# A change to a kernel

A Trainium2 kernel in raw Bass. Each change is traced through the code before it is run; then its result is given, and at the end why.

## The inputs

The reference program's inputs, by name, type and shape:

~~~text
x: float32 [6250, 256]
src: int32 [100000]
dst: int32 [100000]
edge_type_16: int32 [100000]
L0_gnn_relvectors: float32 [16, 256]
L0_gnn_w_ih: float32 [768, 256]
L0_gnn_w_hh: float32 [768, 256]
L0_gnn_b_ih: float32 [768]
L0_gnn_b_hh: float32 [768]
L0_ffn_sW1: float32 [256, 256]
L0_ffn_sb1: float32 [256]
L0_ffn_sW2: float32 [256, 128]
L0_ffn_sb2: float32 [128]
L0_ffn_sW3: float32 [128, 256]
L0_ffn_sb3: float32 [256]
L0_ffn_eW1: float32 [4, 256, 128]
L0_ffn_eb1: float32 [4, 128]
L0_ffn_eW2: float32 [4, 128, 64]
L0_ffn_eb2: float32 [4, 64]
L0_ffn_eW3: float32 [4, 64, 256]
L0_ffn_eb3: float32 [4, 256]
L0_ffn_gW: float32 [256, 4]
L0_ffn_gb: float32 [4]
L1_gnn_W: float32 [256, 256]
L1_gnn_b: float32 [256]
L1_ffn_Wr: float32 [256, 8]
L1_ffn_br: float32 [8]
L1_ffn_ln_g: float32 [8, 256]
L1_ffn_ln_b: float32 [8, 256]
L1_ffn_W1: float32 [8, 256, 1024]
L1_ffn_b1: float32 [8, 1024]
L1_ffn_W2: float32 [8, 1024, 256]
L1_ffn_b2: float32 [8, 256]
~~~

## The kernel

This version passes the check below. Parts that the changes do not touch are left out, as marked.

~~~python
from contextlib import ExitStack
import concourse.bass as bass
# ... lines 3 to 8 stand in the diff
AX = mybir.AxisListType.X
ds = bass.ds
P = 128
N = 6250
D = 256
C = D // P
NE = 100000
RELS = 16
NT = (N + P - 1) // P
NPAD = NT * P
GW = 4
GROUPS = NT // GW
W = GW * P
EP, EJ = 112, 7
CHUNKS = EP * EJ
U = 4
M = 4
MH = 8
KCOLS = CHUNKS + U
PARTS = 3
BIG = float(1 << 20)
EPS = 1e-5
H = 1024
HC = H // P
E0 = 4
E1 = 8
TT = 256
SUB = TT // P
CAP = NPAD + TT
RW = D + 1
CREDIT = 1
LOOP = "the loop's bounds and the edge windows keep it inside"
def program(nc, a, out):
    assert NT == GROUPS * GW + 1 and EP * EJ * P >= NE
    def narrow(value, low, high):
        return nc.s_assert_within(value, low, high, skip_runtime_bounds_check_because=LOOP)
    with ExitStack() as ctx:
        def sem(name):
            return ctx.enter_context(nc.semaphore(name))
        def sb(name, shape, dt, where=None):
            return (where or ctx).enter_context(nc.sbuf_tensor(name, shape, dt))
        bank = [ctx.enter_context(nc.psum_tensor(f"bank{i}", [P, 512], F32)) for i in range(8)]
        table1 = nc.dram_tensor("table1", (NPAD, PARTS * D), BF16).ap()
        table2 = nc.dram_tensor("table2", (NPAD, PARTS * D), BF16).ap()
        routed = nc.dram_tensor("routed", (E1 * CAP, RW), F32).ap()
        results = nc.dram_tensor("results", (2 * NPAD + TT, D), F32).ap()
# ... lines 55 to 57 left out
        ones = sb("ones", [P, P], F32)
        eps = sb("eps", [P, 1], F32)
        zeros = sb("zeros", [P, W], F32)
        inv_deg = sb("inv_deg", [P, NT], F32)
        row_wt = sb("row_wt", [P, NT * 2], F32)
        place = sb("place", [P, NT * 2], I32)
        filler = sb("filler", [P, SUB, RW], F32)
        lists = sb("lists", [1, 3 * E1 + 1], I32)
        ts_idx = sb("ts_idx", [P, GW, E1], F32)
        def x_cols(first, count):
            return x_res[:, ds(first * D, count * D)]
# ... lines 69 to 71 left out
        srcT = sb("srcT", [P, KCOLS], I32, graph)
        windows = sb("windows", [1, 3 * NT], I32, graph)
        rounds = sb("rounds", [1, NT + 1], I32, graph)
        early = sb("early", [1, NT], I32, graph)
        tbase = sb("tbase", [P, NT], F32, graph)
        iota_row = sb("iota_row", [P, P], BF16, graph)
        zlhs = zeros[:, 0:P // 2].bitcast(BF16)
        zrhs = zeros[:, 0:2 * D // 2].bitcast(BF16)
# ... lines 80 to 82 left out
        idx = sb("idx", [P, M * U], I32, graph)
# ... lines 84 to 100 left out
        def settled(eng):
            eng.sem_inc(waits_passed, 1)
        class Chain:
            def __init__(self, eng, name, per):
                self.eng, self.sem, self.per = eng, sem(name), per
            def begin(self, round_):
                base = round_ * self.per
                self.base, self.n = base if isinstance(base, int) else self.eng.snap(base), 0
            def link(self, instruction):
                self.n += 1
                instruction.then_inc(self.sem, 1)
                self.eng.wait_ge(self.sem, self.base + self.n)
            def end(self):
                assert self.n <= self.per, self.n
                if self.n < self.per:
                    self.eng.sem_inc(self.sem, self.per - self.n)
        def first_window(g):
            return 0 if isinstance(g, int) and g == 0 else g * GW - (GW - 1)
        def ln_stats(dve, chain, var_ready, std_ready, g, w, w0):
            settled(dve)
# ... lines 121 to 123 left out
            settled(dve)
# ... lines 125 to 129 left out
        def ln_apply(w0, w):
            for i in range(w):
                last = nc.vector.tensor_scalar(h4[:, i, :], x_cols(w0 + i, 1), mean_var[:, i, 0:1],
                                               rstd[:, i:i + 1], ALU.subtract, ALU.mult)
            return last
        def ln_sqrt(act, var_ready, std_ready, g, w):
            act.wait_ge(var_ready, g + 1)
            nc.scalar.activation(stdev[:, 0:w], mean_var[:, 0:w, 1], ACT.Sqrt,
                                 bias=eps[:, 0:1]).then_inc(std_ready, 1)
# ... lines 139 to 166 left out
        edge_i = [sb(f"edge_i{n}", [P, EJ * P], I32, setup) for n in range(3)]
        edge_f = [sb(f"edge_f{n}", [P, EJ * P], F32, setup) for n in range(3)]
        iw = [sb(f"iw{n}", [P, n_], I32, setup) for n, n_ in enumerate((P, NT, NT * EJ, EJ, GW * E1))]
# ... lines 170 to 177 left out
        coli = sb("coli", [64, 2], I32, setup)
# ... lines 179 to 202 left out
        with nc.Block() as block:
            @block.sync
            def _(sp):
# ... lines 206 to 210 left out
                for n, name in enumerate(("dst", "src", "edge_type_16")):
# ... lines 212 to 218 left out
                sp.sem_inc(s_left, CREDIT)
                def store(g, w):
                    sp.wait_ge(s_lo, CREDIT + 2 * g + (2 if w > 1 else 1))
                    sp.dma_start(table1[ds(g * W, w * P), :].rearrange("(t p) d -> p t d", p=P),
                                 part[:, 0:w, :]).then_inc(s_out, 16)
                    sp.wait_ge(s_out, 16 * g + 16)
                    sp.sem_inc(s_left, 1)
                with sp.Fori(0, GROUPS) as g:
                    store(g, GW)
                store(GROUPS, 1)
            @block.gpsimd
            def _(pool):
# ... lines 231 to 236 left out
                nc.gpsimd.memset(filler[:, :, :], 0.0).then_inc(filler_clear, 1)
                pool.wait_ge(filler_clear, 1)
                nc.gpsimd.iota(filler[:, :, D:RW].bitcast(I32), pattern=[[1, SUB], [1, 1]], base=2 * NPAD,
                               channel_multiplier=SUB)
                nc.gpsimd.memset(ident[:, :], 0.0).then_inc(consts_ready, 1)
                nc.gpsimd.memset(ones[:, :], 1.0).then_inc(consts_ready, 1)
                nc.gpsimd.memset(zeros[:, :], 0.0).then_inc(consts_ready, 1)
# ... lines 244 to 247 left out
                nc.gpsimd.affine_select(out=ustrict[:, :], in_=ones[:, :], compare_op=ALU.is_gt, fill=0.0,
                                        base=0, pattern=[[1, P]], channel_multiplier=-1).then_inc(consts_ready, 1)
            @block.scalar
            def _(act):
                n = 0
                def load(dst, src):
                    nonlocal n
                    n += 1
                    act.dma_start(dst, src, allow_slow_non_contiguous=True).then_inc(loads_done, 16)
# ... lines 257 to 280 left out
                weights["loads"] = n
                def group(g, w):
                    ln_sqrt(act, s_var, s_std, g, w)
                    for half in range((w + 1) // 2):
# ... lines 285 to 287 left out
                        act.wait_ge(s_left, g + CREDIT)
                        nc.scalar.activation(part[:, lo:lo + k, 0:D], h4[:, lo:lo + k, :],
                                             ACT.Copy).then_inc(s_hi, 1)
                    for half in range((w + 1) // 2):
# ... lines 292 to 294 left out
                        nc.scalar.activation(part[:, lo:lo + k, D:2 * D], rest[:, half, 0:k, :],
                                             ACT.Copy).then_inc(s_mid, 1)
                    for half in range((w + 1) // 2):
# ... lines 298 to 300 left out
                        nc.scalar.activation(part[:, lo:lo + k, 2 * D:3 * D], rest[:, half, 0:k, :],
                                             ACT.Copy).then_inc(s_lo, 1)
                act.wait_ge(consts_ready, 4)
                act.sem_inc(s_mid, CREDIT)
                act.sem_inc(s_lo, CREDIT)
                with act.Fori(0, GROUPS) as g:
# ... lines 307 to 310 left out
            def _(dve):
                chain = Chain(dve, "setup_chain", 64)
                chain.begin(0)
# ... lines 314 to 325 left out
                nc.vector.tensor_scalar(kmb[:, :], iw[3][:, :], BIG, None, ALU.subtract)
# ... lines 327 to 338 left out
                low = bmm[0:EP, 1, :].unsqueeze(1).to_broadcast([EP, NT, EJ])
                nc.vector.tensor_tensor(ov[0:EP], top, wlow[0:EP], ALU.is_ge)
                chain.link(nc.vector.scalar_tensor_tensor(ov2[0:EP], wlow[0:EP], float(P), low, ALU.add, ALU.is_gt))
# ... lines 342 to 348 left out
                for n in range(3):
                    dst = (dstT, srcT, typeT)[n]
                    view = dst[:, 0:CHUNKS].rearrange("p (k j) -> p j k", j=EJ)
# ... lines 352 to 362 left out
                chain.link(nc.vector.tensor_scalar(col[0:NT, 4:5], col[0:NT, 2:3], 1.0, None, ALU.subtract))
                chain.link(nc.vector.tensor_tensor(col[0:NT, 5:6], col[0:NT, 3:4], col[0:NT, 4:5], ALU.min))
                chain.link(nc.vector.tensor_tensor(col[0:NT, 6:7], col[0:NT, 2:3], col[0:NT, 5:6], ALU.subtract))
# ... lines 366 to 382 left out
                for n, (dst, blocks) in enumerate(((wihT, 6), (whhT, 6), (gcnT, 2))):
                    for c in range(C):
                        for j0 in range(0, blocks, 4):
# ... lines 386 to 388 left out
                            nc.vector.tensor_copy(dst[:, c, j0 * P:(j0 + k) * P],
                                                  bank[(turned - 1) % 6][:, 0:k * P]).then_inc(raw_copied, 1)
                dve.wait_ge(loads_done, 16 * weights["loads"])
                chain.link(nc.vector.tensor_tensor(brz[:, :], bih[:, 0:4], bhh[:, 0:4], ALU.add))
                chain.end()
                chain = Chain(dve, "table1_chain", 4)
                dve.wait_ge(x_loaded, 16)
                dve.wait_ge(x_tail_loaded, 16)
                def group(g, w):
                    chain.begin(g)
                    ln_stats(dve, chain, s_var, s_std, g, w, g * GW)
                    nc.vector.tensor_copy(ln_mean[:, ds(g * GW, w)], mean_var[:, 0:w, 0])
                    nc.vector.tensor_copy(ln_rstd[:, ds(g * GW, w)], rstd[:, 0:w])
                    dve.wait_ge(s_mid, CREDIT + 2 * g)
                    ln_apply(g * GW, w).then_inc(s_h, 1)
                    dve.wait_ge(s_h, g + 1)
                    for half in range((w + 1) // 2):
                        k, lo = min(2, w - 2 * half), 2 * half
                        dve.wait_ge(s_hi, 2 * g + half + 1)
                        dve.wait_ge(s_lo, CREDIT + 2 * g)
                        nc.vector.tensor_tensor(rest[:, half, 0:k, :], h4[:, lo:lo + k, :],
                                                part[:, lo:lo + k, 0:D], ALU.subtract).then_inc(s_r1, 1)
                    for half in range((w + 1) // 2):
                        k, lo = min(2, w - 2 * half), 2 * half
                        dve.wait_ge(s_mid, CREDIT + 2 * g + half + 1)
                        nc.vector.tensor_tensor(rest[:, half, 0:k, :], rest[:, half, 0:k, :],
                                                part[:, lo:lo + k, D:2 * D], ALU.subtract).then_inc(s_r2, 1)
# ... lines 416 to 420 left out
            def _(pe):
# ... lines 422 to 441 left out
                pe.wait_ge(loads_done, 16 * weights["loads"])
# ... lines 443 to 466 left out
        def window_values(eng, t):
            first = eng.value_load(windows[0:1, ds(t, 1)], min_val=0, max_val=CHUNKS - 1)
# ... lines 469 to 473 left out
        def sp_indices(sp, q):
            def block_indices(n, k):
                slot = ring(sp, n, M)
                sp.wait_ge(q.rows_ready, n + 1)
                sp.dma_start(idx[:, ds(slot, U)], srcT[:, ds(k, U)],
                             allow_slow_non_contiguous=True).then_inc(q.idx_landed, 16)
                sp.wait_ge(q.idx_landed, n * 16 + 16)
                settled(sp)
            with sp.Fori(0, NT) as t:
                first, blocks, before = window_values(sp, t)
# ... lines 484 to 488 left out
        def pool_begin(pool, q, column):
            pool.sem_inc(q.rows_ready, M - 1)
            pool.dma_start(spare[:, column:column + 1], zeros[:, 0:1],
                           allow_slow_non_contiguous=True).then_inc(q.landed[M - 1], 16)
        def pool_rounds(pool, q, r0, r1):
            with pool.Fori(r0, r1) as r:
                for m in range(M):
# ... lines 496 to 507 left out
                    pool.sem_inc(q.rows_ready, 1)
        def pool_end(pool, q, r):
            pool.wait_ge(q.landed[M - 1], r * (16 * U) + 16)
            pool.sem_inc(q.rows_ready, 1)
        def rounds_value(eng, t, low):
            return eng.value_load(rounds[0:1, ds(t, 1)], min_val=low, max_val=NT * CHUNKS // (U * M) + 1)
        def dve_onehots(dve, q, t, late):
            first, blocks, before = window_values(dve, t)
# ... lines 516 to 537 left out
        def pe_window(pe, q, t, acc):
            first, blocks, before = window_values(pe, t)
            wide, low = acc
# ... lines 541 to 543 left out
            with pe.Fori(0, blocks) as j:
# ... lines 545 to 548 left out
                for s in range(U):
                    at, hot_at = ds(narrow(slot + s, 0, M * U - 1), 1), ds(narrow(hot_slot + s, 0, MH * U - 1), 1)
# ... lines 551 to 624 left out
        def pe_d1(pe, g, w):
# ... lines 626 to 635 left out
            pe.wait_ge(S["hi_done"], CREDIT + 2 * g)
            pe.wait_ge(S["r1_done"], CREDIT + 2 * g)
# ... lines 638 to 683 left out
        def pe_d3(pe, g, w):
# ... lines 685 to 708 left out
            for pair in range(2):
                pe.wait_ge(S["l1_act"], 6 * g + 4 + 2 * pair)
# ... lines 711 to 715 left out
        def pe_d4(pe, g, w):
# ... lines 717 to 726 left out
            for half, lo, k in halves(w):
                for i in range(lo, lo + k):
                    acc = bank[3 + half][:, (i - lo) * D:(i - lo + 1) * D]
# ... lines 730 to 734 left out
            for half, lo, k in halves(w):
                for i in range(lo, lo + k):
                    acc = bank[3 + half][:, (i - lo) * D:(i - lo + 1) * D]
# ... lines 738 to 741 left out
        def pe_d5(pe, g, w):
            turn(g, w, 1, 5, "h2_ready", "h2T_ps", pe)
            pe.wait_ge(S["h2T_sb"], g + 1)
            for half, lo, k in halves(w):
                for i in range(lo, lo + k):
                    o = slice((i - lo) * D, (i - lo + 1) * D)
# ... lines 748 to 750 left out
                    last = nc.tensor.matmul(bank[3 + half][:, o], ones[0:1, :], gcn_b[:, :], start=False, stop=True)
                last.then_inc(S["xt_ps"], per_half(w))
        def act_d1(act, g, w):
            n = w * P
            act.wait_ge(S["hT_ps"], g + 1)
            for c in range(C):
                last = nc.scalar.activation(hT[:, c, 0:n], bank[c][:, 0:n], ACT.Copy)
            last.then_inc(S["hT_sb"], 1)
            act.wait_ge(S["ct_ps"], g + 1)
            nc.scalar.activation(ctT[:, 0:n], bank[2][0:RELS, 0:n], ACT.Copy).then_inc(S["ct_sb"], 1)
            for c in range(C):
                b_r, b_z = ((2, 5), (0, 1))[c]
                act.wait_ge(S["r_ps"], 2 * g + c + 1)
                nc.scalar.activation(rT[:, c, 0:n], bank[b_r][:, 0:n], ACT.Sigmoid,
                                     bias=brz[:, c:c + 1]).then_inc(S["r_act"], 1)
                act.wait_ge(S["z_ps"], 2 * g + c + 1)
                nc.scalar.activation(zT[:, c, 0:n], bank[b_z][:, 0:n], ACT.Sigmoid,
                                     bias=brz[:, 2 + c:3 + c]).then_inc(S["z_act"], 1)
            for c in range(C):
                act.wait_ge(S["t2_done"], 2 * g + c + 1)
                nc.scalar.activation(nT[:, c, 0:n], tT[:, c, 0:n], ACT.Tanh,
                                     bias=bih[:, 4 + c:5 + c]).then_inc(S["n_act"], 1)
        def act_d2(act, g, w):
            ln_sqrt(act, S["x1_var"], S["x1_std"], g, w)
        def act_turned(act, g, w, b0, b1, done_ps, done_sb, credit=0):
            act.wait_ge(S[done_ps], credit + g + 1)
            for c, b in enumerate((b0, b1)):
                last = nc.scalar.activation(t0[:, c, 0:w * P], bank[b][:, 0:w * P], ACT.Copy)
            last.then_inc(S[done_sb], 1)
        def act_d3(act, g, w):
            n = w * P
            act_turned(act, g, w, 0, 3, "h1T_ps", "h1T_sb")
            for j, b in enumerate(L1_BANKS):
                act.wait_ge(S["l1_ps"], 6 * g + j + 1)
                nc.scalar.activation(a1T[:, j, 0:n], bank[b][:, 0:n], ACT.Relu,
                                     bias=b_l1[:, j:j + 1]).then_inc(S["l1_act"], 1)
            for j, b in enumerate(L2_BANKS):
                act.wait_ge(S["l2_ps"], 3 * g + j + 1)
                nc.scalar.activation(a2T[:, j, 0:n], bank[b][:, 0:n], ACT.Relu,
                                     bias=b_l2[:, j:j + 1]).then_inc(S["l2_act"], 1)
# ... lines 791 to 794 left out
        def act_d4(act, g, w):
            n = w * P
            act.wait_ge(S["gT_ps"], g + 1)
            nc.scalar.activation(gT[:, 0:n], bank[2][0:E0 + 1, 0:n], ACT.Copy).then_inc(S["gT_sb"], 1)
            ln_sqrt(act, S["x2_var"], S["x2_std"], g, w)
        def act_d5(act, g, w):
            act_turned(act, g, w, 1, 5, "h2T_ps", "h2T_sb", CREDIT)
            act.wait_ge(S["table2_out"], 16 * g + 16)
            for half, lo, k in halves(w):
                act.wait_ge(S["xt_ps"], 2 * g + half + 1)
                nc.scalar.activation(part[:, lo:lo + k, 0:D],
                                     bank[3 + half][:, 0:k * D].rearrange("p (t d) -> p t d", d=D),
                                     ACT.Copy).then_inc(S["hi_done"], per_half(w))
            for half, lo, k in halves(w):
                act.wait_ge(S["r1_done"], CREDIT + 2 * g + half + 1)
                nc.scalar.activation(part[:, lo:lo + k, D:2 * D], rest[:, half, 0:k, :],
                                     ACT.Copy).then_inc(S["mid_done"], per_half(w))
            for half, lo, k in halves(w):
                act.wait_ge(S["r2_done"], 2 * g + half + 1)
                nc.scalar.activation(part[:, lo:lo + k, 2 * D:3 * D], rest[:, half, 0:k, :],
                                     ACT.Copy).then_inc(S["lo_done"], per_half(w))
            act.wait_ge(S["lo_done"], CREDIT + 2 * g + 2)
            act.dma_start(table2[ds(first_window(g) * P, w * P), :].rearrange("(t p) d -> p t d", p=P),
                          part[:, 0:w, :]).then_inc(S["table2_out"], 16)
        def normalised(dve, g, w):
            dve.wait_ge(S["h2T_ps"], CREDIT + g)
            for i in range(w):
                t = first_window(g) + i
                last = nc.vector.tensor_scalar(h4[:, i, :], x_cols(t, 1), ln_mean[:, ds(t, 1)], ln_rstd[:, ds(t, 1)],
                                               ALU.subtract, ALU.mult)
            last.then_inc(S["h4_ready"], 1)
        def dve_d1(dve, chain, g, w):
            n = w * P
            chain.begin(g)
# ... lines 829 to 831 left out
            nc.vector.reciprocal(inv_deg[:, ds(first_window(g), w)], deg[:, 0:w])
# ... lines 833 to 846 left out
            for c in range(C):
                dve.wait_ge(S["n_act"], 2 * g + c + 1)
                chain.link(nc.vector.tensor_tensor(tT[:, c, 0:n], hT[:, c, 0:n], nT[:, c, 0:n], ALU.subtract))
                chain.link(nc.vector.tensor_tensor(tT[:, c, 0:n], tT[:, c, 0:n], zT[:, c, 0:n], ALU.mult))
                nc.vector.tensor_tensor(nT[:, c, 0:n], nT[:, c, 0:n], tT[:, c, 0:n], ALU.add).then_inc(S["hnew"], 1)
        def dve_d2(dve, chain, g, w):
            dve.wait_ge(S["back_ps"], g + 1)
            for half, lo, k in halves(w):
                xs = x_cols(first_window(g) + lo, k)
                last = nc.vector.tensor_tensor(xs, xs, bank[3 + half][:, 0:k * D], ALU.add)
# ... lines 857 to 859 left out
        def dve_d3(dve, chain, g, w):
# ... lines 861 to 865 left out
            nc.vector.tensor_tensor(f0["m"][:, 0:w], m2, m1, ALU.subtract).then_inc(S["mm_ready"], 1)
# ... lines 867 to 876 left out
            dve.sem_inc(S["gates_ready"], 1)
        def dve_d4(dve, chain, g, w):
            dve.wait_ge(S["l2_act"], 3 * g + 3)
            for pair, b in enumerate((1, 5)):
                dve.wait_ge(S["spread_ps"], 2 * g + pair + 1)
                hidden = a2T[:, 1 + pair, 0:w * P]
                nc.vector.tensor_tensor(hidden, hidden, bank[b][:, 0:w * P], ALU.mult).then_inc(S["gated"], 1)
            for half, lo, k in halves(w):
                dve.wait_ge(S["l3_ps"], 2 * g + half + 1)
                xs = x_cols(first_window(g) + lo, k)
                last = nc.vector.tensor_tensor(xs, xs, bank[3 + half][:, 0:k * D], ALU.add)
# ... lines 888 to 890 left out
        def dve_d5(dve, chain, g, w):
            if not (isinstance(g, int) and g == GROUPS):
                normalised(dve, g + 1, GW)
            for half, lo, k in halves(w):
                dve.wait_ge(S["hi_done"], CREDIT + 2 * g + half + 1)
                dve.wait_ge(S["lo_done"], CREDIT + 2 * g)
                nc.vector.tensor_tensor(rest[:, half, 0:k, :], bank[3 + half][:, 0:k * D].rearrange("p (t d) -> p t d", d=D),
                                        part[:, lo:lo + k, 0:D], ALU.subtract).then_inc(S["r1_done"], per_half(w))
            for half, lo, k in halves(w):
                dve.wait_ge(S["mid_done"], 2 * g + half + 1)
                nc.vector.tensor_tensor(rest[:, half, 0:k, :], rest[:, half, 0:k, :],
                                        part[:, lo:lo + k, D:2 * D], ALU.subtract).then_inc(S["r2_done"], per_half(w))
            chain.end()
        sum_chain = [None, None]
        def evacuate1(dve, g, i):
            t = first_window(g) + i
            sums = sum_chain[0]
            sums.begin(t)
            wide, low = BANKS1[i] if not (isinstance(t, int) and t == 0) else BANKS1[GW - 1]
# ... lines 910 to 912 left out
            sums.link(nc.vector.tensor_copy(red4[:, i, :], low[:, 0:D + RELS]))
# ... lines 914 to 919 left out
        def run_graph(gather, steps, eng):
# ... lines 921 to 925 left out
            with eng.Fori(2, GROUPS + 1) as g:
# ... lines 927 to 932 left out
        def dve_gather(dve, q, evacuate):
            def gather(g, i):
# ... lines 935 to 940 left out
                else:
                    with dve.If(t + 1 < NT):
                        dve_onehots(dve, q, narrow(t + 1, 0, NT - 1), False)
                evacuate(dve, g, i)
            return gather
        with nc.Block() as block:
# ... lines 947 to 953 left out
            def _(pe):
                pe.sem_inc(q1.used, MH)
                pe.sem_inc(S["h2T_ps"], CREDIT)
# ... lines 957 to 959 left out
            def _(act):
                act.sem_inc(S["hi_done"], CREDIT)
                act.sem_inc(S["lo_done"], CREDIT)
                act.dma_start(spare[:, 1:2], zeros[:, 0:1], allow_slow_non_contiguous=True).then_inc(S["table2_out"], 16)
# ... lines 964 to 967 left out
            def _(dve):
                chain = Chain(dve, "layer0_chain", 64)
                sum_chain[0] = Chain(dve, "g1_sum_chain", 2)
                dve.sem_inc(S["r1_done"], CREDIT)
# ... lines 972 to 984 left out
        pos = sb("pos", [P, 2 * GW], I32, graph)
        xr = sb("xr", [P, GW, 2, RW], F32, graph)
        q2 = Gather("g2", table2, False)
        names = ("var std xn_ready xnT_ps xnT_sb logit_ps lg_ready ex_ready chosen_ready rank_ps pos_ready "
                 "scattered").split()
        R = {n: sem("r_" + n) for n in names}
        def pe_e1(pe, g, w):
# ... lines 992 to 999 left out
            for i in range(w):
                o = slice(i * E1, (i + 1) * E1)
# ... lines 1002 to 1004 left out
                last = nc.tensor.matmul(bank[2][:, o], ones[0:1, :], br[:, :], start=False, stop=True,
                                        skip_group_check=True)
            last.then_inc(R["logit_ps"], 1)
        def pe_e2(pe, g, w):
# ... lines 1009 to 1011 left out
            nc.tensor.matmul(bank[2][:, W // 2:W // 2 + w * E1], ones[:, :], flat, start=True, stop=True).then_inc(R["rank_ps"], 1)
        def act_e1(act, g, w):
            n = w * P
            act.wait_ge(R["xnT_ps"], g + 1)
            for c in range(C):
                last = nc.scalar.activation(t0[:, c, 0:n], bank[c][:, 0:n], ACT.Copy)
# ... lines 1018 to 1020 left out
        def dve_e1(dve, chain, g, w):
            chain.begin(g)
# ... lines 1023 to 1025 left out
            for i in range(w):
                t = first_window(g) + i
                for s_ in range(2):
                    nc.vector.tensor_scalar(xr[:, i, s_, 0:D], x_cols(t, 1), mean_var[:, i, 0:1], rstd[:, i:i + 1],
                                            ALU.subtract, ALU.mult)
            last = nc.vector.tensor_copy(xr[:, 0:w, :, D:RW].bitcast(I32),
                                         place[:, ds(first_window(g) * 2, w * 2)].rearrange("p (t s a) -> p t s a", s=2, a=1))
            last.then_inc(R["xn_ready"], 1)
        def dve_e2(dve, chain, g, w):
# ... lines 1035 to 1041 left out
            wts = row_wt[:, ds(first_window(g) * 2, w * 2)].rearrange("p (t s) -> p t s", s=2)
# ... lines 1043 to 1061 left out
        def evacuate2(dve, g, i):
            t = first_window(g) + i
            sums = sum_chain[1]
            sums.begin(t)
            wide, low = BANKS2[i] if not (isinstance(t, int) and t == 0) else BANKS2[GW - 1]
# ... lines 1067 to 1069 left out
            sums.link(nc.vector.tensor_copy(window_sum[:, :], low[:, 0:D]))
# ... lines 1071 to 1073 left out
            xs = x_cols(t, 1)
            nc.vector.scalar_tensor_tensor(xs, window_sum[:, :], inv_deg[:, ds(t, 1)], xs,
                                           ALU.mult, ALU.add).then_inc(q2.evacuated, 1)
        def scatter(pool, g, w):
            pool.wait_ge(R["pos_ready"], g + 1)
            settled(pool)
            for i in range(w):
                for s_ in range(2):
                    nc.gpsimd.indirect_dma_start(
                        out=routed, out_offset=bass.IndirectOffsetOnAxis(pos[:, 2 * i + s_:2 * i + s_ + 1], axis=0),
# ... lines 1084 to 1086 left out
        with nc.Block() as block:
            @block.gpsimd
            def _(pool):
                pool.dma_start(spare[:, 3:4], zeros[:, 0:1], allow_slow_non_contiguous=True).then_inc(R["scattered"], 16)
                pool_begin(pool, q2, 2)
                pool_rounds(pool, q2, 0, rounds_value(pool, 1, 1))
                def rounds_between(t0_, t1):
                    r0, r1 = rounds_value(pool, t0_, 1), rounds_value(pool, t1, 1)
                    with pool.If(r1 > r0):
                        pool_rounds(pool, q2, r0, r1)
                def group(g, w):
                    t = first_window(g)
                    rounds_between(t, t + GW)
                    scatter(pool, g - 1, w)
                group(1, 1)
                with pool.Fori(2, GROUPS + 1) as g:
                    group(g, GW)
                pool_end(pool, q2, rounds_value(pool, NT, 1))
                scatter(pool, GROUPS, GW)
                pool.wait_ge(R["scattered"], 16 * 2 * NT + 16)
            @block.sync
            def _(sp):
                sp_indices(sp, q2)
            @block.tensor
            def _(pe):
                pe.sem_inc(q2.used, MH)
                steps = [nothing, lambda g, w: pe_e1(pe, g, w), lambda g, w: pe_e2(pe, g, w), nothing, nothing]
                run_graph(lambda g, i: pe_windows(pe, q2, g, i, BANKS2), steps, pe)
            @block.scalar
            def _(act):
                run_graph(lambda g, i: None, [lambda g, w: ln_sqrt(act, R["var"], R["std"], g, w), lambda g, w: act_e1(act, g, w),
                                              nothing, nothing, nothing], act)
            @block.vector
            def _(dve):
                start = Chain(dve, "count_chain", 32)
                start.begin(0)
                start.link(nc.vector.tensor_scalar(region[:, :], ts_idx[:, 0, :], float(CAP), None, ALU.mult))
                start.link(nc.vector.tensor_copy(count[:, :], region[:, :]))
                chain = Chain(dve, "layer1_chain", 64)
                sum_chain[1] = Chain(dve, "g2_sum_chain", 3)
                run_graph(dve_gather(dve, q2, evacuate2),
                          [lambda g, w, f=f: f(dve, chain, g, w) for f in (dve_e1, dve_e2, dve_e3)] + [nothing, nothing], dve)
                rows_i, tiles_i = lists[0:1, 0:E1], lists[0:1, E1:2 * E1]
                start.link(nc.vector.tensor_tensor(rows_i, count[0:1, :], region[0:1, :], ALU.subtract))
                start.link(nc.vector.tensor_scalar(tiles_i, rows_i, float(TT - 1), float(TT), ALU.add, ALU.max))
                start.link(nc.vector.tensor_single_scalar(tiles_i, tiles_i, TT.bit_length() - 1, ALU.arith_shift_right))
                start.link(nc.vector.memset(lists[0:1, 2 * E1:2 * E1 + 1], 0))
                for e in range(E1):
                    start.link(nc.vector.tensor_tensor(lists[0:1, 2 * E1 + e + 1:2 * E1 + e + 2],
                                                       lists[0:1, 2 * E1 + e:2 * E1 + e + 1],
# ... lines 1137 to 1166 stand in the diff
                with sp.Fori(0, E1) as e:
                    rows_ = sp.value_load(lists[0:1, ds(e, 1)], min_val=0, max_val=NPAD)
                    at = narrow(rows_ + e * CAP, 0, E1 * CAP - TT)
                    sp.dma_start(routed[ds(at, TT), :].rearrange("(p s) d -> p s d", p=P),
# ... lines 1171 to 1290 stand in the diff
        y_landed = [sem(f"y_landed{b}") for b in range(2)]
        c_half, c_used, c_out = (sem("c_" + n) for n in ("half", "used", "out"))
        def all_groups(eng, body):
            with eng.Fori(0, GROUPS // 2) as pair:
                for b in range(2):
                    body(pair * 2 + b, b, pair, GW)
            body(GROUPS, 0, GROUPS // 2, 1)
        assert GROUPS % 2 == 0
        with nc.Block() as block:
            @block.scalar
            def _(act):
                def load(g, b, pair, w):
                    act.wait_ge(c_used, g * GW + GW)
                    act.dma_start(y[b][:, 0:w, :],
                                  results[ds(g * (2 * W), w * 2 * P), :].rearrange("(t p s) d -> p t (s d)", p=P, s=2)
                                  ).then_inc(y_landed[b], 16)
                all_groups(act, load)
            @block.vector
            def _(dve):
                dve.sem_inc(c_used, 2 * GW)
                def group(g, b, pair, w):
                    dve.wait_ge(y_landed[b], pair * 16 + 16)
                    for s in range(2):
                        for i in range(w):
                            t = g * GW + i
                            if s == 1 and i == 0:
                                dve.wait_ge(c_half, g + 1)
                            last = nc.vector.scalar_tensor_tensor(
                                x_cols(t, 1), y[b][:, i, s * D:(s + 1) * D], row_wt[:, ds(t * 2 + s, 1)], x_cols(t, 1),
                                ALU.mult, ALU.add)
                            if s == 1:
                                last.then_inc(c_used, 1)
                        if s == 0:
                            last.then_inc(c_half, 1)
                all_groups(dve, group)
            @block.sync
            def _(sp):
                with sp.Fori(0, GROUPS) as g:
                    sp.wait_ge(c_used, g * GW + 3 * GW)
                    sp.dma_start(out[ds(g * W, W), :].rearrange("(t p) d -> p t d", p=P),
                                 x_cols(g * GW, GW).rearrange("p (t d) -> p t d", d=D)).then_inc(c_out, 16)
# ... lines 1332 to 1334 left out
_INS = ["x", "src", "dst", "edge_type_16", "L0_gnn_relvectors", "L0_gnn_w_ih", "L0_gnn_w_hh", "L0_gnn_b_ih",
# ... lines 1336 to 1338 left out
        "L1_ffn_W1", "L1_ffn_b1", "L1_ffn_W2", "L1_ffn_b2"]
# ... lines 1340 to 1354 left out
~~~

## The check

Each version is built for the chip and then run in the instruction-level simulator with its race detector on. The run must end, and the outputs must be finite and agree with the reference within bounds. A version can fail by a data race, a semaphore race, a deadlock, NaN or inf, wrong values, a read of memory that it has not written, or a refusal by the build. The simulator fills memory that was never written with NaN and refuses most reads of bytes that still belong to an earlier tile.

## Change 1, to the kernel above

~~~diff
--- before.py
+++ after.py
@@ -3,6 +3,7 @@
 from concourse import mybir
 F32 = mybir.dt.float32
 BF16 = mybir.dt.bfloat16
+FR = mybir.dt.float32r
 I32 = mybir.dt.int32
 ALU = mybir.AluOpType
 ACT = mybir.ActivationFunctionType
@@ -1137,30 +1138,44 @@
                                                        lists[0:1, E1 + e:E1 + e + 1], ALU.add))
         graph.close()
         ffn = ctx.enter_context(ExitStack())
-        W1 = [sb(f"W1_{b}", [P, C, H], F32, ffn) for b in range(2)]
-        W2 = [sb(f"W2_{b}", [P, HC, D], F32, ffn) for b in range(2)]
+        W1 = sb("W1", [P, C, H], F32, ffn)
+        W2 = sb("W2", [P, HC, D], F32, ffn)
+        W1_high, W1_low = ([sb(f"W1_{n}{b}", [P, C, H], FR, ffn) for b in range(2)] for n in ("high", "low"))
+        W2_high, W2_low = ([sb(f"W2_{n}{b}", [P, HC, D], FR, ffn) for b in range(2)] for n in ("high", "low"))
+        b2 = sb("b2", [1, D], F32, ffn)
+        b2_high, b2_low = ([sb(f"b2_{n}{b}", [1, D], FR, ffn) for b in range(2)] for n in ("high", "low"))
         b1 = [sb(f"b1_{b}", [P, HC], F32, ffn) for b in range(2)]
-        b2 = [sb(f"b2_{b}", [1, D], F32, ffn) for b in range(2)]
         lng = [sb(f"lng_{b}", [P, 2 * C], F32, ffn) for b in range(2)]
+        one_row = sb("one_row", [1, P], FR, ffn)
         xs = sb("xs", [P, SUB, RW], F32, ffn)
         to = sb("to", [P, SUB], I32, ffn)
-        xeT = sb("xeT", [P, C, TT], F32, ffn)
-        hidT = sb("hidT", [P, HC, TT], F32, ffn)
+        to_next = sb("to_next", [P, SUB], I32, ffn)
+        xe = sb("xe", [P, C, TT], F32, ffn)
+        xe_high, xe_low = (sb(f"xe_{n}", [P, C, TT], FR, ffn) for n in ("high", "low"))
+        hid = sb("hid", [P, HC, TT], F32, ffn)
+        hid_high, hid_low = (sb(f"hid_{n}", [P, HC, TT], FR, ffn) for n in ("high", "low"))
         ys = sb("ys", [P, SUB, D], F32, ffn)
-        w_loaded = [sem(f"w_loaded{b}") for b in range(2)]
-        names = "tail_done to_ready xs_loaded xs_turned xeT_ready g1_ps gelu_done y_ps y_ready y_out expert_done".split()
+        names = ("tail_done raw_loaded small_loaded weights_ready one_ready xs_loaded xs_turned xs_read xe_high "
+                 "xe_ready g1_ps gelu_done hid_high hid_ready y_ps y_ready y_out expert_done").split()
         X = {n: sem("x_" + n) for n in names}
-        WLOADS = 6
-        def expert_tiles(eng, body, before_expert=None):
+        SMALL = 4
+        PAIRS = HC // 2
+        def expert_tiles(eng, body, before_expert=None, after_expert=None):
             with eng.Fori(0, E1 // 2) as pair:
                 for b in range(2):
                     e = pair * 2 + b
                     if before_expert:
-                        before_expert(b, e)
+                        before_expert(b, e, pair)
                     tiles = eng.value_load(lists[0:1, ds(e + E1, 1)], min_val=1, max_val=NPAD // TT + 1)
                     first = eng.value_load(lists[0:1, ds(e + 2 * E1, 1)], min_val=0, max_val=E1 * (NPAD // TT + 1))
                     with eng.Fori(0, tiles) as j:
                         body(b, e, j, eng.snap(first + j))
+                    if after_expert:
+                        after_expert()
+        def all_tiles(eng):
+            return eng.value_load(lists[0:1, 3 * E1:3 * E1 + 1], min_val=E1, max_val=E1 * (NPAD // TT + 1))
+        def weights_ready(eng):
+            return lambda b, e, pair: eng.wait_ge(X["weights_ready"], e + 1)
         with nc.Block() as block:
             @block.sync
             def _(sp):
@@ -1171,120 +1186,182 @@
                                  filler[:, :, :]).then_inc(X["tail_done"], 16)
                 sp.wait_ge(X["tail_done"], 16 * E1)
                 def load(b, e, j, n):
+                    at = narrow(sp.snap(e * CAP + j * TT), 0, E1 * CAP - TT)
                     sp.wait_ge(X["xs_turned"], n + CREDIT)
-                    sp.wait_ge(X["to_ready"], n + CREDIT)
-                    at = narrow(e * CAP + j * TT, 0, E1 * CAP - TT)
+                    sp.wait_ge(X["xs_read"], n + CREDIT)
                     sp.dma_start(xs[:, :, :],
                                  routed[ds(at, TT), :].rearrange("(p s) d -> p s d", p=P)).then_inc(X["xs_loaded"], 16)
                 expert_tiles(sp, load)
+                n = all_tiles(sp)
+                sp.wait_ge(X["xs_turned"], n + CREDIT)
+                sp.wait_ge(X["xs_read"], n + CREDIT)
+                sp.dma_start(xs[:, :, :], routed[0:TT, :].rearrange("(p s) d -> p s d", p=P)).then_inc(X["xs_loaded"], 16)
+                sp.wait_ge(X["xs_loaded"], n * 16 + 16)
+                settled(sp)
             @block.gpsimd
             def _(pool):
-                def load_expert(b, e):
-                    loads = ((W1[b][:, :, :], a["L1_ffn_W1"][ds(e, 1), :, :].rearrange("a (c p) h -> p (a c) h", p=P)),
-                             (W2[b][:, :, :], a["L1_ffn_W2"][ds(e, 1), :, :].rearrange("a (c p) h -> p (a c) h", p=P)),
-                             (b1[b][:, :], a["L1_ffn_b1"][ds(e, 1), :].rearrange("a (c p) -> p (a c)", p=P)),
-                             (b2[b][:, :], a["L1_ffn_b2"][ds(e, 1), :]),
+                def load_raw(e):
+                    pool.dma_start(W1[:, :, :], a["L1_ffn_W1"][ds(e, 1), :, :].rearrange("a (c p) h -> p (a c) h", p=P)
+                                   ).then_inc(X["raw_loaded"], 16)
+                    pool.dma_start(W2[:, :, :], a["L1_ffn_W2"][ds(e, 1), :, :].rearrange("a (c p) h -> p (a c) h", p=P)
+                                   ).then_inc(X["raw_loaded"], 16)
+                def split(b, e, chain):
+                    small = ((b1[b][:, :], a["L1_ffn_b1"][ds(e, 1), :].rearrange("a (c p) -> p (a c)", p=P)),
+                             (b2[:, :], a["L1_ffn_b2"][ds(e, 1), :]),
                              (lng[b][:, 0:C], a["L1_ffn_ln_g"][ds(e, 1), :].rearrange("a (c p) -> p (a c)", p=P)),
                              (lng[b][:, C:2 * C], a["L1_ffn_ln_b"][ds(e, 1), :].rearrange("a (c p) -> p (a c)", p=P)))
-                    assert len(loads) == WLOADS
-                    for dst, src in loads:
-                        pool.dma_start(dst, src, allow_slow_non_contiguous=True).then_inc(w_loaded[b], 16)
-                load_expert(0, 0)
-                load_expert(1, 1)
+                    assert len(small) == SMALL
+                    for dst, src in small:
+                        pool.dma_start(dst, src, allow_slow_non_contiguous=True).then_inc(X["small_loaded"], 16)
+                    chain.begin(e)
+                    pool.wait_ge(X["raw_loaded"], e * 32 + 32)
+                    settled(pool)
+                    nc.gpsimd.tensor_copy(W1_high[b][:, :, :], W1[:, :, :])
+                    chain.link(nc.gpsimd.tensor_copy(W2_high[b][:, :, :], W2[:, :, :]))
+                    nc.gpsimd.tensor_tensor(W1_low[b][:, :, :], W1[:, :, :], W1_high[b][:, :, :].bitcast(F32), ALU.subtract)
+                    chain.link(nc.gpsimd.tensor_tensor(W2_low[b][:, :, :], W2[:, :, :], W2_high[b][:, :, :].bitcast(F32),
+                                                       ALU.subtract))
+                    pool.wait_ge(X["small_loaded"], e * (16 * SMALL) + 16 * SMALL)
+                    settled(pool)
+                    chain.link(nc.gpsimd.tensor_copy(b2_high[b][:, :], b2[:, :]))
+                    chain.link(nc.gpsimd.tensor_tensor(b2_low[b][:, :], b2[:, :], b2_high[b][:, :].bitcast(F32), ALU.subtract))
+                    pool.sem_inc(X["weights_ready"], 1)
+                chain = Chain(pool, "split_chain", 4)
+                nc.gpsimd.tensor_copy(one_row[:, :], ones[0:1, :]).then_inc(X["one_ready"], 1)
+                load_raw(0)
+                split(0, 0, chain)
+                load_raw(1)
                 for s in range(SUB):
                     pool.dma_start(results[2 * NPAD + s * P:2 * NPAD + (s + 1) * P, :],
                                    filler[:, s, 0:D]).then_inc(X["y_out"], 16)
-                def next_expert(b, e):
+                def next_expert(b, e, pair):
                     pool.wait_ge(X["expert_done"], e + CREDIT)
                     settled(pool)
                     if b == 0:
-                        with pool.If(e > 0):
-                            load_expert(1, narrow(e + 1, 1, E1 - 1))
+                        split(1, narrow(e + 1, 1, E1 - 1), chain)
+                        with pool.If(pair < E1 // 2 - 1):
+                            load_raw(narrow(e + 2, 2, E1 - 1))
                     else:
-                        with pool.If(e < E1 - 1):
-                            load_expert(0, narrow(e + 1, 1, E1 - 1))
+                        with pool.If(pair < E1 // 2 - 1):
+                            split(0, narrow(e + 1, 1, E1 - 1), chain)
+                            load_raw(narrow(e + 2, 2, E1 - 1))
                 def store(b, e, j, n):
                     for s in range(SUB):
-                        pool.wait_ge(X["y_ready"], CREDIT + SUB * n + s + 1)
+                        pool.wait_ge(X["y_ready"], n * SUB + s + 1)
                         settled(pool)
                         nc.gpsimd.indirect_dma_start(
                             out=results, out_offset=bass.IndirectOffsetOnAxis(to[:, s:s + 1], axis=0),
                             in_=ys[:, s, :], in_offset=None).then_inc(X["y_out"], 16)
                 expert_tiles(pool, store, next_expert)
-                tiles = pool.value_load(lists[0:1, 3 * E1:3 * E1 + 1], min_val=E1, max_val=E1 * (NPAD // TT + 1))
-                pool.wait_ge(X["y_out"], tiles * (16 * SUB) + 16 * SUB)
+                n = all_tiles(pool)
+                store(0, 0, 0, n)
+                pool.wait_ge(X["y_out"], n * (16 * SUB) + 2 * 16 * SUB)
             @block.tensor
             def _(pe):
-                def weights_here(b, e):
-                    pe.wait_ge(w_loaded[b], (e - b) * (8 * WLOADS) + 16 * WLOADS)
-                def tile(b, e, j, n):
+                def turn_tile(n):
                     pe.wait_ge(X["xs_loaded"], n * 16 + 16)
-                    pe.wait_ge(X["xeT_ready"], n + CREDIT)
                     for c in range(C):
                         for s in range(SUB):
                             o = c * TT + s * P
                             last = nc.tensor.transpose(bank[0][:, o:o + P], xs[:, s, c * P:(c + 1) * P],
                                                        ident[:, :])
                     last.then_inc(X["xs_turned"], 1)
-                    pe.wait_ge(X["xeT_ready"], CREDIT + n + 1)
+                def halves_product(acc, weights_, moving, start, stop):
+                    w_high, w_low = weights_
+                    m_high, m_low = moving
+                    nc.tensor.matmul(acc, w_high, m_high, start=start, stop=False)
+                    nc.tensor.matmul(acc, w_high, m_low, start=False, stop=False)
+                    return nc.tensor.matmul(acc, w_low, m_high, start=False, stop=stop)
+                def tile(b, e, j, n):
+                    pe.wait_ge(X["xe_ready"], n + 1)
                     for hc in range(HC):
                         if hc % 2 == 0:
                             pe.wait_ge(X["gelu_done"], n * HC + hc + 2)
                         o = (hc % 2) * TT
                         for c in range(C):
-                            last = nc.tensor.matmul(bank[1 + hc // 2][:, o:o + TT], W1[b][:, c, hc * P:(hc + 1) * P],
-                                                    xeT[:, c, :], start=c == 0, stop=c == C - 1)
+                            block_ = slice(hc * P, (hc + 1) * P)
+                            last = halves_product(bank[1 + hc // 2][:, o:o + TT],
+                                                  (W1_high[b][:, c, block_], W1_low[b][:, c, block_]),
+                                                  (xe_high[:, c, :], xe_low[:, c, :]), c == 0, c == C - 1)
                         if hc % 2 == 1:
                             last.then_inc(X["g1_ps"], 1)
+                    turn_tile(n + 1)
+                    pe.wait_ge(X["y_ready"], n * SUB + SUB)
                     for s in range(SUB):
-                        pe.wait_ge(X["y_ready"], n * SUB + s + CREDIT)
-                        for hc in range(HC):
-                            if s == 0:
-                                pe.wait_ge(X["gelu_done"], n * HC + HC + hc + 1)
-                            nc.tensor.matmul(bank[5 + s][:, 0:D], hidT[:, hc, s * P:(s + 1) * P], W2[b][:, hc, :],
-                                             start=hc == 0, stop=False)
-                        nc.tensor.matmul(bank[5 + s][:, 0:D], ones[0:1, :], b2[b][:, :], start=False,
-                                         stop=True).then_inc(X["y_ps"], 1)
+                        for b2_half in (b2_high, b2_low):
+                            nc.tensor.matmul(bank[5 + s][:, 0:D], one_row[:, :], b2_half[b][:, :],
+                                             start=b2_half is b2_high, stop=False)
+                    for hc in range(HC):
+                        if hc % 2 == 0:
+                            pe.wait_ge(X["hid_ready"], n * PAIRS + hc // 2 + 1)
+                        for s in range(SUB):
+                            tokens = slice(s * P, (s + 1) * P)
+                            last = halves_product(bank[5 + s][:, 0:D], (hid_high[:, hc, tokens], hid_low[:, hc, tokens]),
+                                                  (W2_high[b][:, hc, :], W2_low[b][:, hc, :]), False, hc == HC - 1)
+                    last.then_inc(X["y_ps"], 1)
+                def expert_end():
+                    nc.tensor.matmul(bank[7][:, 0:P], zeros[:, 0:P], zeros[:, 0:P], start=True,
+                                     stop=True).then_inc(X["expert_done"], 1)
+                for s in range(SUB):
+                    last = nc.tensor.matmul(bank[5 + s][:, 0:D], zeros[:, 0:P], zeros[:, 0:D], start=True, stop=True)
+                last.then_inc(X["y_ps"], 1)
                 pe.sem_inc(X["xs_turned"], CREDIT)
                 pe.sem_inc(X["expert_done"], CREDIT)
-                with pe.Fori(0, E1 // 2) as pair:
-                    for b in range(2):
-                        e = pair * 2 + b
-                        weights_here(b, e)
-                        tiles = pe.value_load(lists[0:1, ds(e + E1, 1)], min_val=1, max_val=NPAD // TT + 1)
-                        first = pe.value_load(lists[0:1, ds(e + 2 * E1, 1)], min_val=0, max_val=E1 * (NPAD // TT + 1))
-                        with pe.Fori(0, tiles) as j:
-                            tile(b, e, j, pe.snap(first + j))
-                        nc.tensor.matmul(bank[7][:, 0:P], zeros[:, 0:P], zeros[:, 0:P], start=True,
-                                         stop=True).then_inc(X["expert_done"], 1)
+                pe.wait_ge(X["one_ready"], 1)
+                turn_tile(0)
+                expert_tiles(pe, tile, weights_ready(pe), expert_end)
             @block.scalar
             def _(act):
                 act.sem_inc(X["gelu_done"], HC)
                 def tile(b, e, j, n):
-                    for hc in range(HC):
-                        if hc % 2 == 0:
-                            act.wait_ge(X["g1_ps"], n * (HC // 2) + hc // 2 + 1)
-                        o = (hc % 2) * TT
-                        nc.scalar.activation(hidT[:, hc, :], bank[1 + hc // 2][:, o:o + TT], ACT.Gelu,
-                                             bias=b1[b][:, hc:hc + 1]).then_inc(X["gelu_done"], 1)
-                expert_tiles(act, tile, lambda b, e: act.wait_ge(w_loaded[b], (e - b) * (8 * WLOADS) + 16 * WLOADS))
+                    for pair in range(PAIRS):
+                        act.wait_ge(X["g1_ps"], n * PAIRS + pair + 1)
+                        for hc in (2 * pair, 2 * pair + 1):
+                            o = (hc % 2) * TT
+                            nc.scalar.activation(hid[:, hc, :], bank[1 + pair][:, o:o + TT], ACT.Gelu,
+                                                 bias=b1[b][:, hc:hc + 1]).then_inc(X["gelu_done"], 1)
+                        act.wait_ge(X["gelu_done"], n * HC + HC + 2 * pair + 2)
+                        both = slice(2 * pair, 2 * pair + 2)
+                        nc.scalar.activation(hid_high[:, both, :], hid[:, both, :], ACT.Copy).then_inc(X["hid_high"], 1)
+                expert_tiles(act, tile, weights_ready(act))
             @block.vector
             def _(dve):
+                chain = Chain(dve, "tile_chain", 1)
+                def leave(n):
+                    dve.wait_ge(X["y_out"], n * (16 * SUB) + 16 * SUB)
+                    chain.begin(n)
+                    chain.link(nc.vector.tensor_copy(to[:, :], to_next[:, :]))
+                def results_out(n):
+                    dve.wait_ge(X["y_ps"], n + 1)
+                    for s in range(SUB):
+                        nc.vector.tensor_copy(ys[:, s, :], bank[5 + s][:, 0:D]).then_inc(X["y_ready"], 1)
                 def tile(b, e, j, n):
                     dve.wait_ge(X["xs_turned"], CREDIT + n + 1)
                     for c in range(C):
-                        last = nc.vector.tensor_scalar(xeT[:, c, :], bank[0][:, c * TT:(c + 1) * TT], lng[b][:, c:c + 1],
+                        last = nc.vector.tensor_scalar(xe[:, c, :], bank[0][:, c * TT:(c + 1) * TT], lng[b][:, c:c + 1],
                                                        lng[b][:, C + c:C + c + 1], ALU.mult, ALU.add)
-                    last.then_inc(X["xeT_ready"], 1)
-                    dve.wait_ge(X["y_out"], n * (16 * SUB) + 16 * SUB)
+                    last.then_inc(X["xe_high"], 1)
+                    dve.wait_ge(X["xe_high"], 2 * n + 1)
+                    nc.vector.tensor_copy(xe_high[:, :, :], xe[:, :, :]).then_inc(X["xe_high"], 1)
+                    dve.wait_ge(X["xe_high"], 2 * n + 2)
+                    nc.vector.tensor_tensor(xe_low[:, :, :], xe[:, :, :], xe_high[:, :, :].bitcast(F32),
+                                            ALU.subtract).then_inc(X["xe_ready"], 1)
+                    leave(n)
                     dve.wait_ge(X["xs_loaded"], n * 16 + 16)
-                    nc.vector.tensor_copy(to[:, :], xs[:, :, D].bitcast(I32)).then_inc(X["to_ready"], 1)
-                    for s in range(SUB):
-                        dve.wait_ge(X["y_ps"], n * 2 + s + 1)
-                        nc.vector.tensor_copy(ys[:, s, :], bank[5 + s][:, 0:D]).then_inc(X["y_ready"], 1)
-                for name in ("xeT_ready", "to_ready", "y_ready"):
-                    dve.sem_inc(X[name], CREDIT)
-                expert_tiles(dve, tile, lambda b, e: dve.wait_ge(w_loaded[b], (e - b) * (8 * WLOADS) + 16 * WLOADS))
+                    nc.vector.tensor_copy(to_next[:, :], xs[:, :, D].bitcast(I32)).then_inc(X["xs_read"], 1)
+                    dve.wait_ge(X["xs_read"], CREDIT + n + 1)
+                    results_out(n)
+                    for pair in range(PAIRS):
+                        dve.wait_ge(X["hid_high"], n * PAIRS + pair + 1)
+                        both = slice(2 * pair, 2 * pair + 2)
+                        nc.vector.tensor_tensor(hid_low[:, both, :], hid[:, both, :], hid_high[:, both, :].bitcast(F32),
+                                                ALU.subtract).then_inc(X["hid_ready"], 1)
+                nc.vector.tensor_copy(to_next[:, :], filler[:, :, D].bitcast(I32)).then_inc(X["xs_read"], CREDIT)
+                dve.wait_ge(X["xs_read"], CREDIT)
+                expert_tiles(dve, tile, weights_ready(dve))
+                n = all_tiles(dve)
+                leave(n)
+                results_out(n)
         ffn.close()
         comb = ctx.enter_context(ExitStack())
         y = [sb(f"y{b}", [P, GW, 2 * D], F32, comb) for b in range(2)]
~~~

### Trace

1. The diff, in order.
 - `FR = float32r` is added.
 - Weights: single raw `W1`, `W2`, `b2` in F32, with double-buffered `*_high`/`*_low` in FR. New `one_row`, `to_next`, `xe`, `xe_high/low`, `hid`, `hid_high/low`.
 - Semaphores: `w_loaded`, `to_ready`, `xeT_ready` go. `raw_loaded`, `small_loaded`, `weights_ready`, `one_ready`, `xs_read`, `xe_high`, `xe_ready`, `hid_high`, `hid_ready` come.
 - sync: loads gated by `xs_turned` and `xs_read`, plus one trailing dummy load.
 - gpsimd: raw loads, `split`, stores one tile late, one extra store.
 - tensor: next tile turned inside the current one, three-term products, banks 0, 1–4, 5–6, 7.
 - scalar: Gelu into `hid`, copy to `hid_high`.
 - vector: splits, `leave`, delayed `results_out`.

2. Space per partition. W1: C·H·4 = 2·1024·4 = 8192 B. W2: 8·256·4 = 8192. Raw 16 KiB; high and low in two buffers 8·8 KiB = 64 KiB; `b2` and its halves 5 KiB; xe ×3 at 2 KiB = 6; hid ×3 at 8 KiB = 24; xs 2056 B, ys 2 KiB, one_row 512 B. About 120 KiB, against about 50 before. The persistent part includes `x_res`: NT = 49, 49·256·4 = 50,176 B if F32 (declared on omitted lines), zeros 2 KiB, filler 2 KiB, others small: roughly 60 KiB. Sum about 180 against about 208 KiB usable; `graph` is closed first. The full total cannot be formed, but margin is tens of KiB.

3. sync and tensor, first trips. PE initially does `turn_tile(0)`: waits `xs_loaded` ≥ 16. SP's load n=0 waits `xs_turned` ≥ 1 (PE's credit, incremented before `turn_tile`) and `xs_read` ≥ 1 (DVE's copy from `filler`). The load lands, 16. PE transposes, `xs_turned` = 2. Load 1 needs `xs_turned` ≥ 2 and `xs_read` ≥ 2, given by DVE tile 0. At the end, with n total tiles T, `turn_tile(T)` in the last tile needs `xs_loaded` ≥ 16T+16, supplied by the dummy load, waiting on `xs_turned` ≥ T+1 (turn_tile(T−1) gives T+1) and `xs_read` ≥ T+1. Counts close. `load` computes `at` before its waits, using only registers.

4. Does `turn_tile(n+1)` overwrite bank 0 while DVE reads tile n? PE waited `xe_ready` ≥ n+1 at tile n's start, which follows DVE's read of bank 0, through `xe_high`. For `turn_tile(0)`, earlier blocks have ended. Ordered.

5. Cross-tile deadlock on y? PE tile n waits `y_ready` ≥ 2n+2, given by DVE `results_out(n)` of tile n, which waits `y_ps` ≥ n+1. PE's prologue zero matmuls give 1, and each tile one more. DVE order in tile n: xe, `leave(n)` waits `y_out` ≥ 32n+32, copy `xs_read`, `results_out(n)`. Prologue `y_out` = 32 by pool's filler stores. Pool's store(n) waits `y_ready` ≥ 2n+s+1, from `results_out(n)`, then reaches 32n+64. So `leave(n+1)` at 32n+64 closes. Final: `leave(T)`, `results_out(T)`, pool `store(0,0,0,T)` and wait 32T+64: stores 2 + 2(T+1) DMAs = 64+32T. Closes.

6. Data of `to`: tile 0 takes the filler's rows at base 2·NPAD, spare rows, so zeros from banks 5–6 go there. In tile n, `to` gets tile n−1's indices; `results_out(n)` emits tile n−1's sums. Consistent. Does pool read `to` after the copy? It waits `y_ready`, incremented after `chain.link` waited for the copy. `xs_read` waits CREDIT+n+1 before the next iteration's read of `to_next`. Ordered.

7. Scalar. `gelu_done` starts at 8. PE hc=0 waits 8n+2, hc=6 waits 8n+8, so it sees tile n−1's reads: at n=1, 10 means Gelus 0,1 of tile 0 done. ACT waits `g1_ps` 4n+pair+1. But ACT writes `hid[hc]` for tile n: has DVE read tile n−1's `hid`? PE's tile n begins, with its wait for `xe_ready` n+1 by DVE, after tile n−1's `hid_ready`s were waited by PE (4(n−1)+4). PE's `g1_ps` carries this. `hid_high` rewritten after PE's tile n−1 reads: the last `y_ps` matmul precedes on PE, MATMULs complete in order. `hid_low` likewise: DVE writes after `hid_high` of tile n. The same holds for `xe_high`: DVE writes it in tile n+1 once `xs_turned` reaches n+3 from `turn_tile(n+1)`, i.e. CREDIT+n+2, placed after the first-layer products. `xe` itself is DVE-only, its reader awaited? `xe_low`'s reader of `xe` of tile n is awaited by PE before that turn. Closed.

8. `hid_low` write waits `hid_high` ≥ 4n+pair+1; ACT completes `hid` before. Closed. `lng[b]` on DVE and `b1[b]` on ACT for expert e: `weights_ready` ≥ e+1.

9. Split buffer reuse. Setup: split(0,0), load_raw(1). next_expert at e=0 (b=0) waits `expert_done` ≥ 1, the credit, then split(1,1): raw wait 64; load_raw(2). For e=1: `expert_done` ≥ 2, expert 0 finished; split(0,2): writes W_high[0]; raw wait 96; load_raw(3). e=2: ≥ 3, expert 1 done; split(1,3). e=7: pair 3, skipped; e=6: split(1,7), no load. Raw loads 0..7, all within range. The pool's split(1,1) precedes store for tile 0, only delaying. expert_end of e needs PE tiles, which need stores within e: pool waits `expert_done` ≥ e+1, meaning expert e−1 ended, whose loop of stores pool had already issued. Last tile of e−1 needs `y_ready` for that tile, via `leave` needing the previous store. Closes.

10. Does `expert_done` cover ACT and DVE readers of `b1[b]` and `lng[b]`? `turn_tile(n+1)` crosses experts, without weights. DVE's `lng[b]` read is followed by `xe_ready`, ACT's Gelu by `hid_ready`; both awaited by PE before `expert_end`. The matmul's increment follows the earlier MATMULs.

11. Raw reuse: load_raw follows split's chain links, covering `W2_high`, `W2_low`. The unlinked `W1_high` copy and `W1_low` subtract precede a linked instruction on the same pool queue. The Trainium skill says core k starts N+1 only when its own share of N is done; a completion of the later instruction by all cores therefore implies the earlier. Pool `W1_low` reads own partitions' `W1_high` after a link. `weights_ready` by `sem_inc` follows the last link; this also covers the small loads, waited in full. `b2` reload in the next split occurs before `chain.begin`, after the previous links. Chain count: links 4, per 4. Race on shared `raw_loaded`: waits at 32e+32 with only that many issued. `small_loaded` is likewise 64e+64.

12. Operand legality. FR outputs are written by Pool copy, ACT Copy and DVE copy; low halves by a subtract with FR output; the product and bias matmuls pair FR with FR: `one_row` with `b2_half`, `hid_high` with `W2_high`. Rounded-on-write semantics give high+low near F32. ACT.Copy to FR on the tile and Gelu alternate without trouble. `tensor_copy(...).then_inc(X["xs_read"], CREDIT)` is 1. fp32r moving size 256 fits a bank. The zero matmul to banks 5/6 is F32, separate group.

13. Accumulation in a bank: bank 1+hc//2 holds two halves with sequential groups; hc odd's `start` clears the bank bits only after hc even's group finished. Banks 5 and 6 each have one group, interleaved across different banks. Stop at hc=7. `halves_product` with start False continues the bias group. Closed.

14. `one_row` copy reads `ones` on pool; PE waits `one_ready`. The semaphore waits on `xe_high` 2n+1 and 2n+2 have one incrementer. `xs_turned` is mixed: PE credit `sem_inc` before the transposes that raise it, so the credit can only be met in order. `gelu_done` starts with ACT's own `sem_inc`. `y_out` prologue 32 waits at exactly full counts: at `leave(0)` only two DMAs are out, since store(0) awaits `results_out(0)`, after `leave(0)`. For two stores sharing a semaphore, only the full sum is awaited.

15. Unordered DRAM: results' spare rows are written by filler DMAs and the dummy store of tile 0. `leave(0)` waits 32 before `results_out(0)`, and pool's store follows through `y_ready`. Between the two indirect stores of one tile, rows differ by partition and s. Filler stores against padding-row stores: a later store follows `leave`. The trailing `xs` load reads `routed` rows whose scatters were complete; its bank 0 turn is awaited by nobody, but the block's end follows. `xs_read` of that tile is absent, and SP awaits the load itself.

16. The riskiest new access is the next tile's transpose into bank 0 together with rewriting `xe_high`; `pe.wait_ge(X["xe_ready"], n + 1)` and the placement of `turn_tile(n + 1)` after the first-layer products close it. Nothing found fails on every schedule; what remains is a builder rule on FR or space from omitted lines. The forecast is a pass.

Verdict before the run: it passes the check (chance of passing: 73 in 100).

### Result

The version passed the check.

## Why change 1 passed

A near version deadlocked:

~~~text
DeadlockException: Deadlock detected!
simulate(): machine quiescent with 15 timeline(s) still parked — deadlock:
  Core 0: DVE waits for an instruction of its own.
  The program has branches, so an instruction said to be still to come may never run.
  Core 0: DVE is stuck at I-11956 (FusedRegOps, just before kernel.py:1348): tile_chain (Sem236) is 2 and must be >= 3. DVE I-10632 (TensorCopy, kernel.py:1330) adds 1 on each pass of its loop, and DVE is stuck in that loop at I-11956; 2 more instructions would add to it.
[cut]
~~~

From that version to this one:

~~~diff
--- before.py
+++ after.py
@@ -1198,4 +1198,5 @@
                 sp.dma_start(xs[:, :, :], routed[0:TT, :].rearrange("(p s) d -> p s d", p=P)).then_inc(X["xs_loaded"], 16)
                 sp.wait_ge(X["xs_loaded"], n * 16 + 16)
+                settled(sp)
             @block.gpsimd
             def _(pool):
@@ -1215,4 +1216,5 @@
                     chain.begin(e)
                     pool.wait_ge(X["raw_loaded"], e * 32 + 32)
+                    settled(pool)
                     nc.gpsimd.tensor_copy(W1_high[b][:, :, :], W1[:, :, :])
                     chain.link(nc.gpsimd.tensor_copy(W2_high[b][:, :, :], W2[:, :, :]))
@@ -1221,4 +1223,5 @@
                                                        ALU.subtract))
                     pool.wait_ge(X["small_loaded"], e * (16 * SMALL) + 16 * SMALL)
+                    settled(pool)
                     chain.link(nc.gpsimd.tensor_copy(b2_high[b][:, :], b2[:, :]))
                     chain.link(nc.gpsimd.tensor_tensor(b2_low[b][:, :], b2[:, :], b2_high[b][:, :].bitcast(F32), ALU.subtract))
@@ -1324,5 +1327,5 @@
             @block.vector
             def _(dve):
-                chain = Chain(dve, "tile_chain", 2)
+                chain = Chain(dve, "tile_chain", 1)
                 def leave(n):
                     dve.wait_ge(X["y_out"], n * (16 * SUB) + 16 * SUB)
~~~

The fragile place is `chain = Chain(dve, "tile_chain", 1)`. `begin(n)` sets the base to n·per, and `leave` makes exactly one `link`, which adds 1 and waits for base + 1. It never calls `end()`, which would add the missing per − n. So per must equal the one link made.

With per 1, call n waits for n + 1 and the semaphore then stands at n + 1. The final `leave(n)` after `expert_tiles` waits for T + 1 after T earlier links, so it also closes.

The near version had per 2. Call 0 waits for 1 and gets 1. Call 1 has base 2, waits for 3, and its own link brings the semaphore only to 2. The message gives exactly that: `tile_chain` "is 2 and must be >= 3", with the vector engine stuck in the loop whose TensorCopy adds 1 a pass. The rule comes from `Chain` in the code and is confirmed by the message.

The other counts agree: `split_chain` has four links and per 4; the store, turn and `y_ps` counts meet their waits through the last tile. `pe.wait_ge(X["xe_ready"], n + 1)` keeps the early turn off bank 0 while it is still read.

The trace in hindsight. Steps 3, 5 and 9 decided the forecast by counting the waits through the first and last tiles, and those counts hold on recount. The gap is `tile_chain`: step 6 mentions that `chain.link` waits for the copy, but its base, its per of 1 and the missing `end()` were never counted; step 11 counted only the split's four links. That is the count on which the near version stopped. Step 2's space sum rested on left-out lines for `x_res`, and step 12 assumed rounding on write; the pass settles the space for the build and shows the outputs within bounds in the simulator, but it does not by itself show that the FR writes round. A chip run is not run.

To carry over. When a change adds a chain whose base is the round times a fixed step, count the links per round: without an `end()`, in a chain begun for more than one round, they must equal the step, and round 1, not round 0, shows the mismatch.
